# A change to a kernel

A Trainium2 kernel in Tile. Each change is traced through the code before it is run; then its result is given, and at the end why.

## The inputs

From the reference program:

~~~python
kernel_name = 'mk_adj_resnorm_d2_adj_512_c99611'
def setup_inputs(seed: int = 0):
    np.random.seed(seed)
    _w = jnp.asarray
    def _rec_inputs():
        import jax
        import jax.numpy as jnp
        _gk = jax.random.key(seed)
        x = -0.0002928 + 1 * jax.random.normal(jax.random.fold_in(_gk, 1), (128, 128, 512), jnp.float32)
        _a = jax.random.bernoulli(jax.random.fold_in(_gk, 2), 0.125, (128, 128, 128))
        adj = _a
        return x, adj
    x, adj = _rec_inputs()
    def _L0_gnn_setup():
        import jax, jax.numpy as jnp
        import numpy as np
        QUERY_DIM = 512
        HEADS = 4
        DIM_HEAD = 64
        INNER = HEADS * DIM_HEAD
        B, N = (4, 2048)
        key = jax.random.key(seed)
        ks = jax.random.split(key, 6)
        s = 1.0 / np.sqrt(QUERY_DIM)
        x = jax.random.normal(ks[0], (B, N, QUERY_DIM), dtype=jnp.float32)
        adjacency_mask = jax.random.randint(ks[1], (B, N, N), 0, 2) > 0
        Wq = jax.random.normal(ks[2], (QUERY_DIM, INNER), dtype=jnp.float32) * s
        Wk = jax.random.normal(ks[3], (QUERY_DIM, INNER), dtype=jnp.float32) * s
        Wv = jax.random.normal(ks[4], (QUERY_DIM, INNER), dtype=jnp.float32) * s
        Wo = jax.random.normal(ks[5], (INNER, QUERY_DIM), dtype=jnp.float32) * (1.0 / np.sqrt(INNER))
        bo = jnp.zeros((QUERY_DIM,), dtype=jnp.float32)
        return {'x': x, 'adjacency_mask': adjacency_mask, 'Wq': Wq, 'Wk': Wk, 'Wv': Wv, 'Wo': Wo, 'bo': bo}
    _L0_gnn_all = _L0_gnn_setup()
    _L0_gnn_in = {k: v for k, v in _L0_gnn_all.items() if k in ('Wq', 'Wk', 'Wv', 'Wo', 'bo', )}
    del _L0_gnn_all
    def _L1_gnn_setup():
        import jax, jax.numpy as jnp
        import numpy as np
        EMB = 512
        HEADS = 8
        HEAD_DIM = 64
        INNER = HEADS * HEAD_DIM
        B, S = (2, 2048)
        SCALE = HEAD_DIM ** (-0.5)
        MIN_SCORE = -1000000000.0
        LN_EPS = 1e-05
        key = jax.random.key(seed)
        ks = jax.random.split(key, 6)
        x = jax.random.normal(ks[0], (B, S, EMB), dtype=jnp.float32)
        graph_mask = jax.random.uniform(ks[1], (B, S, S)) < 0.05
        gamma = jnp.ones((EMB,), jnp.float32)
        beta = jnp.zeros((EMB,), jnp.float32)
        w_qkv = jax.random.normal(ks[2], (3 * INNER, EMB), jnp.float32) * EMB ** (-0.5)
        w_out = jax.random.normal(ks[3], (EMB, INNER), jnp.float32) * INNER ** (-0.5)
        b_out = jnp.zeros((EMB,), jnp.float32)
        return {'x': x, 'graph_mask': graph_mask, 'gamma': gamma, 'beta': beta, 'w_qkv': w_qkv, 'w_out': w_out, 'b_out': b_out}
    _L1_gnn_all = _L1_gnn_setup()
    _L1_gnn_in = {k: v for k, v in _L1_gnn_all.items() if k in ('gamma', 'beta', 'w_qkv', 'w_out', 'b_out', )}
    del _L1_gnn_all
    return {
        "x": x,
        "adj": adj,
        "L0_gnn_Wq": _L0_gnn_in["Wq"],
        "L0_gnn_Wk": _L0_gnn_in["Wk"],
        "L0_gnn_Wv": _L0_gnn_in["Wv"],
        "L0_gnn_Wo": _L0_gnn_in["Wo"],
        "L0_gnn_bo": _L0_gnn_in["bo"],
        "L1_gnn_gamma": _L1_gnn_in["gamma"],
        "L1_gnn_beta": _L1_gnn_in["beta"],
        "L1_gnn_w_qkv": _L1_gnn_in["w_qkv"],
        "L1_gnn_w_out": _L1_gnn_in["w_out"],
        "L1_gnn_b_out": _L1_gnn_in["b_out"],
    }
~~~

## The kernel

This version passes the check below.

~~~python
from contextlib import ExitStack
import numpy as np
import concourse.bass as bass
import concourse.tile as tile
from concourse import mybir
from concourse._compat import with_exitstack
from concourse.masks import make_identity
F32 = mybir.dt.float32
U8 = mybir.dt.uint8
AF = mybir.ActivationFunctionType
ALU = mybir.AluOpType
AX = mybir.AxisListType
PSUM = bass.MemoryType.PSUM
P = 128
D = 64
G = 2
EPS = 1e-5
NEG0 = -float(np.finfo(np.float32).max)
NEG1 = -1e9
SCALE = D ** -0.5
@with_exitstack
def kernel_body(ctx: ExitStack, tc: tile.TileContext, x, adj, wq, wk, wv, wo, bo,
                            gamma, beta, w_qkv, w_out, b_out, out):
    nc = tc.nc
    B, N, E = x.shape
    KC = E // P
    NG = B // G
    T = G * N
    INNER = (wq.shape[1], w_out.shape[1])
    HEADS = (INNER[0] // D, INNER[1] // D)
    const = ctx.enter_context(tc.tile_pool(name="const", bufs=1))
    one = ctx.enter_context(tc.tile_pool(name="one", bufs=1))
    two = ctx.enter_context(tc.tile_pool(name="two", bufs=2))
    three = ctx.enter_context(tc.tile_pool(name="three", bufs=3))
    six = ctx.enter_context(tc.tile_pool(name="six", bufs=6))
    dram = ctx.enter_context(tc.tile_pool(name="dram", bufs=2, space=bass.MemoryType.DRAM))
    ps_mm = ctx.enter_context(tc.tile_pool(name="ps_mm", bufs=4, space=PSUM))
    ps_st = ctx.enter_context(tc.tile_pool(name="ps_st", bufs=1, space=PSUM))
    ctx.enter_context(tc.manual_schedule())
    def mm_tile(name):
        return ps_mm.tile([P, 512], F32, tag="mm", name=name)
    later = []
    def flush():
        while later:
            later.pop(0)()
    R, M = {}, {}
    spare = []
    def spare_rows(pool, tag, n):
        rows_n = pool.tile([P, n, E], F32, tag=tag, name=f"raw_{tag}_{len(spare)}")
        spare.extend(rows_n[:, i] for i in range(n))
    for i in range(4):
        spare_rows(six, "r", 2)
    for tag, n in (("qk1", 4), ("v1", 2), ("xT1", 2)):
        spare_rows(one, tag, n)
    def load(g):
        if g >= NG:
            return
        R[g] = six.tile([P, G, E], F32, tag="r", name=f"r_{g}")
        M[g] = six.tile([P, G, N], U8, tag="m", name=f"m_{g}")
        nc.sync.dma_start(R[g], x[g * G:(g + 1) * G].rearrange("b n e -> n b e"))
        nc.sync.dma_start(M[g], adj[g * G:(g + 1) * G].rearrange("b i j -> i b j"))
    load(0)
    ident = const.tile([P, P], F32, name="ident")
    make_identity(nc, ident)
    eye = const.tile([P, P], U8, name="eye")
    nc.vector.tensor_copy(eye, ident)
    mhalf = const.tile([P, 4], F32, name="mhalf")
    nc.gpsimd.memset(mhalf, -0.5)
    HF = INNER[0] // 2
    w0 = const.tile([P, KC, 2, 3, HF], F32, name="w0")
    ws0 = const.tile([P, 3, KC // 2, 3, HF], F32, name="ws0")
    for i, w in enumerate((wq, wk, wv)):
        for h in range(2):
            nc.sync.dma_start(w0[:, :, h, i, :], w[:, h * HF:(h + 1) * HF].rearrange("(c p) f -> p c f", p=P))
    nc.scalar.activation(w0[:, :, :, 0, :], w0[:, :, :, 0, :], AF.Copy, scale=SCALE)
    load(1)
    wo0 = const.tile([P, INNER[0] // P, E], F32, name="wo0")
    nc.sync.dma_start(wo0, wo.rearrange("(c p) f -> p c f", p=P))
    bias0 = const.tile([P, E], F32, name="bias0")
    nc.sync.dma_start(bias0, bo[None, :].to_broadcast([P, E]))
    bias1 = const.tile([P, E], F32, name="bias1")
    nc.sync.dma_start(bias1, b_out[None, :].to_broadcast([P, E]))
    w1 = const.tile([P, KC, 3 * INNER[1]], F32, name="w1")
    wo1 = const.tile([P, INNER[1] // P, E], F32, name="wo1")
    gb_raw = const.tile([2 * KC, P], F32, name="gb_raw")
    gb = const.tile([P, 2 * KC], F32, name="gb")
    setup = []
    def load_transposed(dst, src, name, scaled=0):
        rows, cols = src.shape
        raws = []
        for r in range(rows // P):
            raw = spare.pop(0)
            nc.sync.dma_start(raw, src[r * P:(r + 1) * P, :])
            raws.append(raw)
        def part(r):
            raw = raws[r]
            pt = mm_tile(f"{name}t_{r}")
            for c in range(cols // P):
                nc.tensor.transpose(pt[:, c * P:(c + 1) * P], raw[:, c * P:(c + 1) * P], ident)
            to = dst[:, :, r * P:(r + 1) * P]
            pt = pt.rearrange("p (c f) -> p c f", f=P)
            if r * P < scaled:
                nc.scalar.activation(to, pt, AF.Copy, scale=SCALE)
            elif r % 2:
                nc.scalar.copy(to, pt)
            else:
                nc.vector.tensor_copy(to, pt)
        setup.extend(lambda r=r: part(r) for r in range(rows // P))
    nc.sync.dma_start(gb_raw[:KC], gamma.rearrange("(c p) -> c p", p=P))
    nc.sync.dma_start(gb_raw[KC:], beta.rearrange("(c p) -> c p", p=P))
    def turn_gamma_beta():
        pt = mm_tile("gb_t")
        nc.tensor.transpose(pt[:, :2 * KC], gb_raw, ident[:2 * KC, :2 * KC])
        nc.vector.tensor_copy(gb, pt[:, :2 * KC])
    I1 = INNER[1]
    KH = KC // 2
    w1qk = w1[:, :, :2 * I1].rearrange("p c (t h f) -> p c t h f", t=2, h=2)
    w1v = w1[:, :, 2 * I1:].rearrange("p c (h f) -> p c h f", h=2)
    wsqk = const.tile([P, 3, KH, 2, I1 // 2], F32, name="wsqk")
    wsv = const.tile([P, 3, KH, I1 // 2], F32, name="wsv")
    def weight_sums():
        for w, ws in ((w1qk, wsqk), (w1v, wsv)):
            for c in range(KH):
                if w is w1qk:
                    b11, b12 = w[:, c, :, 0], w[:, c, :, 1]
                    b21, b22 = w[:, KH + c, :, 0], w[:, KH + c, :, 1]
                else:
                    b11, b12 = w[:, c, 0], w[:, c, 1]
                    b21, b22 = w[:, KH + c, 0], w[:, KH + c, 1]
                combine(b11, b12, b21, b22, ws[:, 0, c], ws[:, 1, c], ws[:, 2, c])
    def combine(b11, b12, b21, b22, t2, t3, t4):
        nc.vector.tensor_sub(t3, b22, b12)
        nc.vector.tensor_sub(b12, b12, b11)
        nc.vector.tensor_sub(t2, b22, b12)
        nc.vector.tensor_sub(t4, b21, t2)
    def weight_sums_0():
        combine(*(w0[:, c:c + KH, h].rearrange("p c t f -> p c (t f)") for c in (0, KH) for h in range(2)),
                *(ws0[:, i].rearrange("p c t f -> p c (t f)") for i in range(3)))
    WSO = tuple(const.tile([P, 3, i // P // 2, E // 2], F32, name=f"wso{l}") for l, i in enumerate(INNER))
    def weight_sums_out(l):
        hk = INNER[l] // P // 2
        w = (wo0, wo1)[l]
        combine(*(w[:, c:c + hk, h * E // 2:(h + 1) * E // 2] for c in (0, hk) for h in range(2)),
                *(WSO[l][:, i] for i in range(3)))
    weight_sums_0()
    load_transposed(w1, w_qkv, "w_qkv", scaled=INNER[1])
    setup.append(turn_gamma_beta)
    setup.append(weight_sums)
    setup.append(lambda: weight_sums_out(0))
    load_transposed(wo1, w_out, "w_out")
    setup.append(lambda: weight_sums_out(1))
    WO = (wo0, wo1)
    RATIO, XT, QK, V, QKV = {}, {}, {}, {}, {}
    def put(t, name):
        scr = dram.tile(list(t.shape), F32, tag=name.split("_")[0], name=name)
        nc.sync.dma_start(scr, t)
        return scr
    def fetch(dst, scr):
        src = scr.rearrange("(a r) q x -> r q a x", r=32)
        for q in range(4):
            nc.sync.dma_start(dst[32 * q:32 * q + 32], src[:, q])
    SCR, RAW = {}, {}
    def turn(l, g):
        if not 0 <= g < NG:
            return
        t = one.tile([P, 4, G * KC * 32], F32, tag="turned_in", name=f"turned{l}_{g}")
        for b in range(G):
            nc.vector.transpose(t.rearrange("p a (b c i) -> p a b c i", b=G, c=KC)[:, :, b],
                                R[g][:, b].rearrange("p (c a i) -> p a c i", a=4, i=32))
        SCR[l] = put(t, f"scr{l}_{g}")
    def arrive(l, g):
        if not 0 <= g < NG:
            return
        RAW[l] = one.tile([P, 4, G, KC, 32], F32, tag="raw", name=f"raw{l}_{g}")
        fetch(RAW[l].rearrange("p a b c i -> p a (b c i)"), SCR[l])
    def first_transposed():
        xT = XT[0, 0] = one.tile([P, KC, T], F32, tag="xT0", name="xT0_0")
        for b in range(G):
            pt = mm_tile(f"xt_{b}")
            for c in range(KC):
                nc.tensor.transpose(pt[:, c * N:(c + 1) * N], R[0][:, b, c * P:(c + 1) * P], ident)
            (nc.scalar.copy, nc.vector.tensor_copy)[b](xT[:, :, b * N:(b + 1) * N],
                                                       pt.rearrange("p (c n) -> p c n", c=KC))
        sums(0, 0)
    def in_order(g):
        if not 0 <= g < NG:
            return
        xT = XT[0, g] = one.tile([P, KC, T], F32, tag="xT0", name=f"xT0_{g}")
        for b in range(G):
            nc.scalar.copy(xT[:, :, b * N:(b + 1) * N].rearrange("p c (a j) -> p a c j", a=4),
                           RAW[0][:, :, b])
        sums(0, g)
    def finish(g):
        if not 0 <= g < NG:
            return
        raw = RAW[1]
        xT = XT[1, g] = one.tile([P, KC, T], F32, tag="xT1", name=f"xT1_{g}")
        for c in range(KC):
            nc.scalar.activation(xT[:, c, :].rearrange("p (b a j) -> p b a j", b=G, a=4),
                                 raw[:, :, :, c, :].rearrange("p a b j -> p b a j"),
                                 AF.Identity, bias=gb[:, KC + c:KC + c + 1], scale=gb[:, c:c + 1])
        sums(1, g)
    def sums(l, g):
        xs = XS[l, g] = one.tile([P, 4, KH, N], F32, tag=f"xs{l}", name=f"xs{l}_{g}")
        halves_sums(xs, XT[l, g].rearrange("p (h c) (b n) -> p b h c n", h=2, b=2))
    def halves_sums(xs, a):
        s1, s2, s3, s4 = (xs[:, i] for i in range(4))
        for o, a0, a1, op in ((s1, a[:, 1, 0], a[:, 1, 1], ALU.add),
                              (s2, s1, a[:, 0, 0], ALU.subtract),
                              (s4, a[:, 0, 1], s2, ALU.subtract),
                              (s3, a[:, 0, 0], a[:, 1, 0], ALU.subtract)):
            nc.gpsimd.tensor_tensor(o, a0, a1, op=op)
    XS, ACC, EV = {}, {}, {}
    INTO = {1: ("a", True), 2: ("c", True), 6: ("a", False), 5: ("f", True), 7: ("a", False),
            4: ("a", False), 3: ("f", False)}
    def product(kind, g, i):
        if not 0 <= g < NG:
            return
        xT = XT[1, g].rearrange("p (h c) (b n) -> p b h c n", h=2, b=2)
        xs = XS[1, g]
        left = {1: xT[:, 0, 0], 2: xT[:, 0, 1], 3: xs[:, 3], 4: xT[:, 1, 1], 5: xs[:, 0],
                6: xs[:, 1], 7: xs[:, 2]}[i]
        w, ws = (w1qk, wsqk) if kind == "qk" else (w1v, wsv)
        def right(c):
            return {1: lambda: w[:, c, :, 0] if kind == "qk" else w[:, c, 0],
                    2: lambda: w[:, KH + c, :, 0] if kind == "qk" else w[:, KH + c, 0],
                    3: lambda: w[:, KH + c, :, 1] if kind == "qk" else w[:, KH + c, 1],
                    4: lambda: ws[:, 2, c], 5: lambda: w[:, c, :, 1] if kind == "qk" else w[:, c, 1],
                    6: lambda: ws[:, 0, c], 7: lambda: ws[:, 1, c]}[i]()
        which, first = INTO[i]
        if first and which == "c":
            ACC[kind, which] = mm_tile(f"{kind}{which}_{g}")
        elif first:
            ACC[kind, which] = ps_st.tile([P, 512], F32, tag=which, name=f"{kind}{which}_{g}")
        acc = ACC[kind, which]
        if kind == "qk":
            todo = [(acc[:, (t * 2 + j) * P:(t * 2 + j + 1) * P], right(c)[:, t, j * P:(j + 1) * P],
                     left[:, c], c) for t in range(2) for j in range(2) for c in range(KH)]
        else:
            todo = [(acc[:, :I1 // 2], left[:, c], right(c), c) for c in range(KH)]
        for n, (o, lhsT, rhs, c) in enumerate(todo):
            nc.tensor.matmul(o, lhsT, rhs, start=first and n == 0, stop=n == len(todo) - 1,
                             skip_group_check=True)
        taken(kind, g, i, acc)
    def taken(kind, g, i, acc):
        if i == 1:
            if kind == "qk":
                QK[1, g] = one.tile([P, 2 * I1 // P, T], F32, tag="qk1", name=f"qk1_{g}")
            else:
                V[1, g] = one.tile([P, G, I1], F32, tag="v1", name=f"v1_{g}")
        n = 512 if kind == "qk" else I1 // 2
        src = acc[:, :n]
        def whole(b, h):
            if kind == "qk":
                return QK[1, g].rearrange("p (t h j) n -> p t h j n", t=2, h=2)[:, :, h, :, b * N:(b + 1) * N]
            return V[1, g][:, b, h * n:(h + 1) * n]
        def like(ap, b, h):
            return ap.rearrange("p (t j n) -> p t j n", t=2, j=2) if kind == "qk" else ap
        if i in (1, 5, 6):
            e = one.tile([P, 512], F32, tag=f"e{i}", name=f"e{kind}{i}_{g}")[:, :n]
            EV[kind, i] = e
            nc.scalar.copy(e, src)
        elif i == 4:
            nc.scalar.copy(whole(1, 0), like(src, 1, 0))
        elif i in (2, 3, 7):
            b, h, e = {2: (0, 0, 1), 3: (0, 1, 6), 7: (1, 1, 5)}[i]
            nc.vector.tensor_add(whole(b, h), like(src, b, h), like(EV[kind, e], b, h))
    def product_0(g, *which):
        if not 0 <= g < NG:
            return
        xT = XT[0, g].rearrange("p (h c) (b n) -> p b h c n", h=2, b=2)
        xs = XS[0, g]
        for i in which:
            left = {1: xT[:, 0, 0], 2: xT[:, 0, 1], 3: xs[:, 3], 4: xT[:, 1, 1], 5: xs[:, 0],
                    6: xs[:, 1], 7: xs[:, 2]}[i]
            right = {1: w0[:, :KH, 0], 2: w0[:, KH:, 0], 3: w0[:, KH:, 1], 4: ws0[:, 2],
                     5: w0[:, :KH, 1], 6: ws0[:, 0], 7: ws0[:, 1]}[i]
            bank, first = INTO[i]
            if i == 1:
                QKV[g] = two.tile([P, G, 2, 3, P], F32, tag="qkv0", name=f"qkv0_{g}")
            if first and bank == "c":
                ACC[0, bank] = mm_tile(f"c0_{g}")
            elif first:
                ACC[0, bank] = ps_st.tile([P, 512], F32, tag=f"{bank}0", name=f"{bank}0_{g}")
            acc = ACC[0, bank]
            todo = [(t, c) for t in range(3) for c in range(KH)]
            for n, (t, c) in enumerate(todo):
                lhsT, rhs = (right[:, c, t], left[:, c]) if t < 2 else (left[:, c], right[:, c, t])
                nc.tensor.matmul(acc[:, t * P:(t + 1) * P], lhsT, rhs, start=first and n == 0,
                                 stop=n == len(todo) - 1, skip_group_check=True)
            src = acc[:, :3 * P]
            def whole(b, h):
                return QKV[g][:, b, h].rearrange("p t n -> p (t n)")
            if i in (1, 5, 6):
                EV[0, i] = one.tile([P, 3 * P], F32, tag=f"e0_{i}", name=f"e0_{i}_{g}")
                nc.scalar.copy(EV[0, i], src)
            elif i == 4:
                nc.scalar.copy(whole(1, 0), src)
            else:
                b, h, e = {2: (0, 0, 1), 3: (0, 1, 6), 7: (1, 1, 5)}[i]
                nc.vector.tensor_add(whole(b, h), src, EV[0, e])
    def out_product(l, g, *which):
        if not 0 <= g < NG:
            return
        aT, so = AT[l, g], SO[l, g]
        hk = INNER[l] // P // 2
        w, ws = WO[l], WSO[l]
        EH = E // 2
        for i in which:
            left = {1: aT[:, 0, :hk], 2: aT[:, 0, hk:], 3: so[:, 3], 4: aT[:, 1, hk:], 5: so[:, 0],
                    6: so[:, 1], 7: so[:, 2]}[i]
            right = {1: w[:, :hk, :EH], 2: w[:, hk:, :EH], 3: w[:, hk:, EH:], 4: ws[:, 2],
                     5: w[:, :hk, EH:], 6: ws[:, 0], 7: ws[:, 1]}[i]
            bank, first = INTO[i]
            if first and bank == "c":
                ACC["o", bank] = mm_tile(f"oc{l}_{g}")
            elif first:
                ACC["o", bank] = ps_st.tile([P, 512], F32, tag=(bank, f"{bank}0")[l], name=f"o{bank}{l}_{g}")
            acc = ACC["o", bank][:, :EH]
            for c in range(hk):
                nc.tensor.matmul(acc, left[:, c], right[:, c], start=first and c == 0, stop=c == hk - 1,
                                 skip_group_check=True)
            b, h = {1: (0, 0), 2: (0, 0), 6: (0, 1), 3: (0, 1), 5: (1, 1), 7: (1, 1), 4: (1, 0)}[i]
            part = R[g][:, b, h * EH:(h + 1) * EH]
            nc.vector.tensor_add(part, acc, part)
    SM, SUM, NMAX, PT, AT, SO = {}, {}, {}, {}, {}, {}
    def members(k):
        s, b = divmod(k, G)
        return [(l, g, b) for l, g in ((0, s - 1), (1, s - 3)) if 0 <= g < NG]
    def scores(k):
        both = members(k)
        made = []
        for l, g, b in both:
            H_ = HEADS[l]
            ps = [mm_tile(f"sc{l}_{g}_{b}_{s}").rearrange("p (k n) -> p k n", n=N) for s in range(2)]
            t = slice(b * N, (b + 1) * N)
            for h in range(H_):
                r = slice((h % 2) * D, (h % 2 + 1) * D)
                if l == 0:
                    q_, k_ = (QKV[g][r, b, h // 2, i, :] for i in range(2))
                else:
                    q_, k_ = (QK[1, g][r, i * H_ // 2 + h // 2, t] for i in range(2))
                nc.tensor.matmul(ps[h % 2][:, h // 2, :], q_, k_, start=True, stop=True)
            made.append((l, g, b, ps))
        return made
    def with_self(g):
        if 0 <= g < NG:
            nc.vector.tensor_tensor(M[g], M[g], eye[:, None, :].to_broadcast([P, G, N]), op=ALU.max)
    def masked(made, layer):
        for l, g, b, ps in made:
            if l != layer:
                continue
            K = HEADS[l] // 2
            mask = M[g][:, b, :]
            sm = two.tile([P, 2, K, N], F32, tag=f"sm{l}", bufs=1, name=f"sm{l}_{g}_{b}")
            nc.gpsimd.memset(sm, (NEG0, NEG1)[l])
            for s in range(2):
                nc.vector.copy_predicated(sm[:, s], mask[:, None, :].to_broadcast([P, K, N]),
                                          ps[s][:, :K, :])
            nmax = three.tile([P, 2, K], F32, tag=f"nmax{l}", name=f"nmax{l}_{g}_{b}")
            nc.vector.tensor_reduce(nmax, sm, AX.X, ALU.max, negate=True)
            total = three.tile([P, 2, K], F32, tag=f"total{l}", name=f"total{l}_{g}_{b}")
            SM[l, g, b], SUM[l, g, b], NMAX[l, g, b] = sm, total, nmax
    def exps(l, k):
        b = k % G
        g = k // G - (1, 3)[l]
        if not 0 <= g < NG:
            return
        K = HEADS[l] // 2
        sm, nmax, total = SM[l, g, b], NMAX.pop((l, g, b)), SUM[l, g, b]
        for s in range(2):
            for k in range(K):
                nc.scalar.activation(sm[:, s, k, :], sm[:, s, k, :], AF.Exp, bias=nmax[:, s, k:k + 1],
                                     accum_out=total[:, s, k:k + 1])
    def normalised(k):
        for l, g, b in members(k):
            K = HEADS[l] // 2
            sm = SM[l, g, b]
            rec = three.tile([P, 2, K], F32, tag=f"rec{l}", name=f"rec{l}_{g}_{b}")
            nc.vector.reciprocal(rec, SUM.pop((l, g, b)))
            nc.gpsimd.tensor_tensor(sm, sm, rec[:, :, :, None].to_broadcast([P, 2, K, N]),
                                    op=ALU.mult)
    def blocks(k):
        both = members(k)
        if not both:
            return
        slots = {0: (0, HEADS[0]), 1: (HEADS[0], HEADS[0] + HEADS[1])}
        t = one.tile([P, 4, sum(HEADS), 32], F32, tag="turned", name=f"turned_{k}")
        pT = one.tile([P, 4, sum(HEADS), 32], F32, tag="pT", bufs=2, name=f"pT_{k}")
        for l, g, b in both:
            lo, hi = slots[l]
            sm = SM.pop((l, g, b)).rearrange("p s k (q r) -> p q (s k) r", r=32)
            nc.vector.transpose(t[:, :, lo:hi, :], sm)
            PT[l, g, b] = pT[:, :, lo:hi, :]
        lo, hi = slots[both[0][0]][0], slots[both[-1][0]][1]
        t, pT = (u[:, :, lo:hi, :].rearrange("p a h i -> p a (h i)") for u in (t, pT))
        SCR["p"] = pT, put(t, f"scrp{hi - lo}_{k}")
    def probs_arrive(k):
        if members(k):
            fetch(*SCR["p"])
    def attend(s):
        for l, g in ((0, s - 2), (1, s - 4)):
            if not 0 <= g < NG:
                continue
            K = HEADS[l] // 2
            aT = AT[l, g] = one.tile([P, G, K, N], F32, tag=f"aT{l}", name=f"aT{l}_{g}")
            for b in range(G):
                pT = PT.pop((l, g, b))
                if l == 1 or b == 0:
                    pm = mm_tile(f"av{l}_{g}_{b}").rearrange("p (k n) -> p k n", n=N)
                for h in range(HEADS[l]):
                    i, kk = h % 2, h // 2
                    o = pm[i * D:(i + 1) * D, (b * K if l == 0 else 0) + kk, :]
                    v = (QKV[g][:, b, kk, 2, i * D:(i + 1) * D] if l == 0
                         else V[1, g][:, b, h * D:(h + 1) * D])
                    nc.tensor.matmul(o.rearrange("p (a r) -> p a r", r=32), v, pT[:, :, i * K + kk, :],
                                     start=True, stop=True)
                if l == 1:
                    nc.scalar.copy(aT[:, b], pm)
                elif b == G - 1:
                    nc.scalar.copy(aT.rearrange("p b k n -> p (b k) n"), pm)
    def out_sums(l, g):
        if not 0 <= g < NG:
            return
        K = HEADS[l] // 2
        so = SO[l, g] = one.tile([P, 4, K // 2, N], F32, tag=("so", "xs0")[l], name=f"so{l}_{g}")
        halves_sums(so, AT[l, g].rearrange("p b (h c) n -> p b h c n", h=2))
    def addend(l, g):
        if not 0 <= g < NG:
            return
        if l == 1:
            for b in range(G):
                nc.scalar.activation(R[g][:, b], R[g][:, b], AF.Copy, scale=RATIO[g][:, b:b + 1])
        nc.gpsimd.tensor_tensor(R[g], R[g], (bias0, bias1)[l][:, None, :].to_broadcast([P, G, E]),
                                op=ALU.add)
    MV = {}
    def stats(l, g, b):
        if not 0 <= g < NG:
            return
        if b == 0:
            MV[l, g] = two.tile([P, G, nc.vector.BN_AGGR_DIM], F32, tag="mv", name=f"mv{l}_{g}")
        st = three.tile([P, nc.vector.BN_STATS_DIM], F32, tag="st", name="st")
        nc.vector.bn_stats(st, R[g][:, b])
        nc.vector.bn_aggr(MV[l, g][:, b], st)
        if b == G - 1:
            roots(l, g)
    def roots(l, g):
        mv = MV[l, g]
        n = 2 - l
        ve = two.tile([P, 2, G], F32, tag="ve", name=f"ve{l}_{g}")
        nc.gpsimd.tensor_scalar_add(ve[:, 0], mv[:, :, 1], EPS)
        if l == 0:
            nc.gpsimd.tensor_scalar(ve[:, 1], mv[:, :, 1], 1.0 + EPS, EPS * EPS, op0=ALU.mult,
                                    op1=ALU.add)
        root = two.tile([P, 2, G], F32, tag="root", name=f"root{l}_{g}")
        nc.gpsimd.tensor_tensor(root[:, :n].rearrange("p i b -> p (i b)"),
                                ve[:, :n].rearrange("p i b -> p (i b)"), mhalf[:, :n * G], op=ALU.pow)
        if l == 0:
            ratio = RATIO[g] = three.tile([P, G], F32, tag="ratio", bufs=5, name=f"ratio_{g}")
            nc.gpsimd.tensor_tensor(ratio, ve[:, 1], root[:, 1], op=ALU.mult)
            nc.gpsimd.tensor_tensor(ratio, ratio, root[:, 0], op=ALU.mult)
            later.append(lambda: norms_0(g, mv, root))
        else:
            shift = two.tile([P, G], F32, tag="shift", name=f"shift_{g}")
            nc.gpsimd.tensor_tensor(shift, mv[:, :, 0], root[:, 0], op=ALU.mult)
            nc.gpsimd.tensor_scalar_mul(shift, shift, -1.0)
            later.append(lambda: norms_1(g, shift, root))
    def norms_0(g, mv, root):
        for b in range(G):
            nc.vector.tensor_scalar(R[g][:, b], R[g][:, b], mv[:, b, 0:1], root[:, 1, b:b + 1],
                                    op0=ALU.subtract, op1=ALU.mult)
    def norms_1(g, shift, root):
        for b in range(G):
            nc.scalar.activation(R[g][:, b], R[g][:, b], AF.Identity, bias=shift[:, b:b + 1],
                                 scale=root[:, 0, b:b + 1])
        nc.sync.dma_start(out[g * G:(g + 1) * G].rearrange("b n e -> n b e"), R[g])
    def step(s):
        def p(kind, *which, g=s - 2):
            for i in which:
                product(kind, g, i)
            if setup:
                setup.pop(0)()
        k = 2 * s
        if s:
            load(s + 1)
        made = scores(k)
        masked(made, 0)
        masked(made, 1)
        exps(0, k)
        addend(0, s - 2)
        with_self(s - 2)
        p("qk", 4, g=s - 3)
        product_0(s, 1)
        attend(s)
        exps(1, k)
        out_sums(0, s - 2)
        product_0(s, 5)
        p("", g=-1)
        product_0(s, 2)
        addend(1, s - 4)
        p("", g=-1)
        out_product(0, s - 2, 1, 5, 2)
        normalised(k)
        out_product(0, s - 2, 6)
        product_0(s, 6)
        p("", g=-1)
        out_product(0, s - 2, 3)
        stats(0, s - 2, 0)
        out_product(0, s - 2, 7)
        product_0(s, 3)
        p("", g=-1)
        out_product(0, s - 2, 4)
        product_0(s, 7)
        stats(0, s - 2, 1)
        p("v", 1, 5, g=s - 3)
        blocks(k)
        product_0(s, 4)
        p("v", 2, g=s - 3)
        flush()
        turn(1, s - 2)
        arrive(1, s - 2)
        probs_arrive(k)
        k += 1
        made = scores(k)
        masked(made, 0)
        p("v", 6, g=s - 3)
        out_sums(1, s - 4)
        out_product(1, s - 4, 1)
        exps(0, k)
        masked(made, 1)
        p("v", 3, g=s - 3)
        exps(1, k)
        out_product(1, s - 4, 5, 2)
        p("v", 7, g=s - 3)
        out_product(1, s - 4, 6)
        p("v", 4, g=s - 3)
        normalised(k)
        finish(s - 2)
        turn(0, s + 1)
        blocks(k)
        out_product(1, s - 4, 3)
        stats(1, s - 4, 0)
        out_product(1, s - 4, 7)
        arrive(0, s + 1)
        probs_arrive(k)
        p("qk", 1)
        p("qk", 5)
        out_product(1, s - 4, 4)
        stats(1, s - 4, 1)
        p("qk", 2)
        p("qk", 6)
        in_order(s + 1)
        flush()
        p("qk", 3, 7)
    first_transposed()
    for s in range(NG + 4):
        step(s)
    assert not setup
_INS = ['x', 'adj', 'L0_gnn_Wq', 'L0_gnn_Wk', 'L0_gnn_Wv', 'L0_gnn_Wo', 'L0_gnn_bo', 'L1_gnn_gamma',
        'L1_gnn_beta', 'L1_gnn_w_qkv', 'L1_gnn_w_out', 'L1_gnn_b_out']
_OUTS = [((128, 128, 512), 'float32')]
def kernel(**inputs):
    import numpy as _np
    import concourse.bacc as _bacc
    import concourse.tile as _tile
    from concourse import mybir as _mybir
    from concourse.bass_utils import run_bass_kernel_spmd as _run
    nc = _bacc.Bacc("TRN2", target_bir_lowering=False, num_devices=1)
    arrays, args = {}, []
    for name in _INS:
        a = _np.ascontiguousarray(inputs[name])
        arrays[f"in_{name}_dram"] = a
        args.append(nc.dram_tensor(f"in_{name}_dram", a.shape, _mybir.dt.from_np(a.dtype), kind="ExternalInput").ap())
    for i, (shape, dtype) in enumerate(_OUTS):
        dt = _mybir.dt.from_np(_np.dtype(dtype))
        args.append(nc.dram_tensor(f"out_{i}_dram", shape, dt, kind="ExternalOutput").ap())
    with _tile.TileContext(nc) as tc:
        kernel_body(tc, *args)
    r = _run(nc, [arrays], core_ids=[0])
    got = tuple(r.results[0][f"out_{i}_dram"] for i in range(len(_OUTS)))
    return got[0]
~~~

## The check

Each version is built for the chip and then run in the instruction-level simulator with its race detector on. The run must end, and the outputs must be finite and agree with the reference within bounds. A version can fail by a data race, a semaphore race, a deadlock, NaN or inf, wrong values, a read of memory that it has not written, or a refusal by the build. The simulator fills memory that was never written with NaN and refuses most reads of bytes that still belong to an earlier tile. Tile gives a tile its slot at its first write; tiles of one tag take their slots in the order in which the code first writes them, while other ready work may be reordered; a deadlock over slots is found when the kernel is built.

## Change 1, to the kernel above

~~~diff
--- before.py
+++ after.py
@@ -380,21 +380,25 @@
             nc.vector.reciprocal(rec, SUM.pop((l, g, b)))
             nc.gpsimd.tensor_tensor(sm, sm, rec[:, :, :, None].to_broadcast([P, 2, K, N]),
                                     op=ALU.mult)
-    def blocks(k):
+    def blocks(k, *layers):
         both = members(k)
         if not both:
             return
         slots = {0: (0, HEADS[0]), 1: (HEADS[0], HEADS[0] + HEADS[1])}
-        t = one.tile([P, 4, sum(HEADS), 32], F32, tag="turned", name=f"turned_{k}")
-        pT = one.tile([P, 4, sum(HEADS), 32], F32, tag="pT", bufs=2, name=f"pT_{k}")
+        if 0 in layers:
+            SCR["t"] = (one.tile([P, 4, sum(HEADS), 32], F32, tag="turned", name=f"turned_{k}"),
+                        one.tile([P, 4, sum(HEADS), 32], F32, tag="pT", bufs=2, name=f"pT_{k}"))
+        t, pT = SCR["t"]
         for l, g, b in both:
-            lo, hi = slots[l]
-            sm = SM.pop((l, g, b)).rearrange("p s k (q r) -> p q (s k) r", r=32)
-            nc.vector.transpose(t[:, :, lo:hi, :], sm)
-            PT[l, g, b] = pT[:, :, lo:hi, :]
-        lo, hi = slots[both[0][0]][0], slots[both[-1][0]][1]
-        t, pT = (u[:, :, lo:hi, :].rearrange("p a h i -> p a (h i)") for u in (t, pT))
-        SCR["p"] = pT, put(t, f"scrp{hi - lo}_{k}")
+            if l in layers:
+                lo, hi = slots[l]
+                sm = SM.pop((l, g, b)).rearrange("p s k (q r) -> p q (s k) r", r=32)
+                nc.vector.transpose(t[:, :, lo:hi, :], sm)
+                PT[l, g, b] = pT[:, :, lo:hi, :]
+        if 1 in layers:
+            lo, hi = slots[both[0][0]][0], slots[both[-1][0]][1]
+            t, pT = (u[:, :, lo:hi, :].rearrange("p a h i -> p a (h i)") for u in (t, pT))
+            SCR["p"] = pT, put(t, f"scrp{hi - lo}_{k}")
     def probs_arrive(k):
         if members(k):
             fetch(*SCR["p"])
@@ -455,20 +459,21 @@
         root = two.tile([P, 2, G], F32, tag="root", name=f"root{l}_{g}")
         nc.gpsimd.tensor_tensor(root[:, :n].rearrange("p i b -> p (i b)"),
                                 ve[:, :n].rearrange("p i b -> p (i b)"), mhalf[:, :n * G], op=ALU.pow)
+        shift = two.tile([P, G], F32, tag="shift", name=f"shift{l}_{g}")
+        nc.gpsimd.tensor_tensor(shift, mv[:, :, 0], root[:, n - 1], op=ALU.mult)
+        nc.gpsimd.tensor_scalar_mul(shift, shift, -1.0)
         if l == 0:
             ratio = RATIO[g] = three.tile([P, G], F32, tag="ratio", bufs=5, name=f"ratio_{g}")
             nc.gpsimd.tensor_tensor(ratio, ve[:, 1], root[:, 1], op=ALU.mult)
             nc.gpsimd.tensor_tensor(ratio, ratio, root[:, 0], op=ALU.mult)
-            later.append(lambda: norms_0(g, mv, root))
+            later.append(lambda: norms_0(g, mv, shift, root))
         else:
-            shift = two.tile([P, G], F32, tag="shift", name=f"shift_{g}")
-            nc.gpsimd.tensor_tensor(shift, mv[:, :, 0], root[:, 0], op=ALU.mult)
-            nc.gpsimd.tensor_scalar_mul(shift, shift, -1.0)
             later.append(lambda: norms_1(g, shift, root))
-    def norms_0(g, mv, root):
-        for b in range(G):
-            nc.vector.tensor_scalar(R[g][:, b], R[g][:, b], mv[:, b, 0:1], root[:, 1, b:b + 1],
-                                    op0=ALU.subtract, op1=ALU.mult)
+    def norms_0(g, mv, shift, root):
+        nc.vector.tensor_scalar(R[g][:, 0], R[g][:, 0], mv[:, 0, 0:1], root[:, 1, 0:1],
+                                op0=ALU.subtract, op1=ALU.mult)
+        nc.scalar.activation(R[g][:, 1], R[g][:, 1], AF.Identity, bias=shift[:, 1:2],
+                             scale=root[:, 1, 1:2])
     def norms_1(g, shift, root):
         for b in range(G):
             nc.scalar.activation(R[g][:, b], R[g][:, b], AF.Identity, bias=shift[:, b:b + 1],
@@ -497,25 +502,25 @@
         product_0(s, 5)
         p("", g=-1)
         product_0(s, 2)
-        addend(1, s - 4)
         p("", g=-1)
         out_product(0, s - 2, 1, 5, 2)
         normalised(k)
+        addend(1, s - 4)
         out_product(0, s - 2, 6)
         product_0(s, 6)
         p("", g=-1)
+        blocks(k, 0)
         out_product(0, s - 2, 3)
+        p("v", 1, g=s - 3)
+        out_product(0, s - 2, 7)
         stats(0, s - 2, 0)
-        out_product(0, s - 2, 7)
+        p("v", 5, g=s - 3)
         product_0(s, 3)
-        p("", g=-1)
         out_product(0, s - 2, 4)
+        stats(0, s - 2, 1)
+        p("v", 2, g=s - 3)
         product_0(s, 7)
-        stats(0, s - 2, 1)
-        p("v", 1, 5, g=s - 3)
-        blocks(k)
-        product_0(s, 4)
-        p("v", 2, g=s - 3)
+        blocks(k, 1)
         flush()
         turn(1, s - 2)
         arrive(1, s - 2)
@@ -528,19 +533,19 @@
         out_product(1, s - 4, 1)
         exps(0, k)
         masked(made, 1)
+        product_0(s, 4)
+        exps(1, k)
         p("v", 3, g=s - 3)
-        exps(1, k)
         out_product(1, s - 4, 5, 2)
         p("v", 7, g=s - 3)
-        out_product(1, s - 4, 6)
+        out_product(1, s - 4, 6, 3)
         p("v", 4, g=s - 3)
         normalised(k)
+        turn(0, s + 1)
         finish(s - 2)
-        turn(0, s + 1)
-        blocks(k)
-        out_product(1, s - 4, 3)
+        out_product(1, s - 4, 7)
         stats(1, s - 4, 0)
-        out_product(1, s - 4, 7)
+        blocks(k, 0, 1)
         arrive(0, s + 1)
         probs_arrive(k)
         p("qk", 1)
~~~

### Trace

1. The hunks, in order.
 - `blocks` takes `*layers`. The `turned` and `pT` tiles are made when 0 is in `layers` and kept in `SCR["t"]`. The put happens when 1 is in `layers`.
 - `roots` computes `shift` for both layers (tag `shift`, two slots) with `root[:, n - 1]`. `norms_0` puts batch 1 on ScalarE.
 - First half of `step`: `addend(1, s - 4)` moves behind `normalised(k)`. `blocks(k, 0)` comes early and `blocks(k, 1)` late. Layer 1's `v` products 1, 5 and 2 are interleaved with `out_product(0, s - 2, ...)` (PSUM tags `a`, `f`). `product_0(s, 4)` leaves this half.
 - Second half: `product_0(s, 4)` follows `masked(made, 1)`. `out_product(1, ...)` 6 and 3 join, 7 moves, `turn(0, s + 1)` precedes `finish(s - 2)`, and `blocks(k, 0, 1)` comes late.

2. Does split `blocks` put unwritten columns? At s=1, `members(2)` holds only layer 0 (g=0), so `blocks(k, 0)` writes heads 0:4. `blocks(k, 1)` then takes lo, hi = 0, 4. At s=3, k=6, both layers exist: 0:4 are written early, 4:12 late, and the put covers 0:12. At s=65 only layer 1 remains (g=62). The call with 0 still makes the tiles, and the put covers 4:12. All put columns are written in each case.

3. Can `SCR["t"]` be stale? Every k calls with 0 before or together with 1, under the same `members(k)`. `turn` uses the integer keys 0 and 1, so no key is overwritten. The single `turned` slot is next written after the earlier put, whose reads need nothing later. Closed.

4. Is `shift` right for layer 0? With l=0, n=2 and `root[:, n - 1]` is `root[:, 1]`, the column `norms_0` multiplies by. `root * x - mean * root` equals `(x - mean) * root`. With l=1, n=1 and the column is 0, as before. Bias and scale are `[P, 1]` SBUF operands, which the Trainium skill (ScalarE: Activation LUTs) allows. The lambda takes the `shift` of its own call and is flushed in the same half step. The arithmetic stands.

5. Do the moved `stats` calls see finished rows? `out_product` adds 1, 2 (0,0) and 6, 3 (0,1) to batch 0, and 5, 7 (1,1) and 4 (1,0) to batch 1. In both layers `stats(.., 0)` follows 3, and `stats(.., 1)` follows 4. `addend(1, s - 4)` still precedes `out_product(1, s - 4, 1)`. Nothing wrong there.

6. Is the setup list still consumed in time? It holds 12 + 1 + 1 + 1 + 4 + 1 = 20 entries. First-half calls of `p` before: `qk` 4, four empty, `v` 1,5 and `v` 2, seven. After: `qk` 4, three empty, `v` 1, `v` 5, `v` 2, seven. The second half still has eight calls. Twenty are gone during s=1, before layer 1's weights are used at s=2.

7. Which PSUM slots do the interleaved groups share? `ps_mm` has four slots of one 2 KiB bank, and `ps_st` is `bufs=1` with tags `a`, `f`, `a0`, `f0`: eight banks, all of PSUM. The users:
 - `product` takes `tag=which`, so `a` and `f`.
 - `product_0` takes `tag=f"{bank}0"`, so `a0` and `f0`.
 - `out_product` takes `tag=(bank, f"{bank}0")[l]`, so layer 0 takes `a`, `f` and layer 1 takes `a0`, `f0`.
 `INTO` sends products 1, 6, 7 and 4 to bank `a`, with only product 1 making the tile, and 5 and 3 to `f`.

8. Run tag `a` in the first half of s=3. `out_product(0, 1, 1, 5, 2)` makes `oa0_1` in the only `a` slot with product 1. `out_product(0, 1, 6)` continues it. After `out_product(0, s - 2, 3)` comes `p("v", 1, g=s - 3)`, with g=0: `ACC[kind, which] = ps_st.tile([P, 512], F32, tag=which, ...)`, the tile `va_0` of tag `a`. Its first matmul needs that slot.

9. Is `oa0_1` finished then? No. The next line is `out_product(0, s - 2, 7)`, which reads `acc = ACC["o", bank][:, :EH]` under key `("o", "a")`, still `oa0_1`, and accumulates with `start=False`. `out_product(0, s - 2, 4)` does the same later, and each is followed by a VectorE `tensor_add` from that tile. The release of `oa0_1` depends on all of these accessors. They stand after the `va_0` matmul on TensorE, and `tc.manual_schedule()` keeps the written order. The Trainium skill (TensorE: Matmul & The Clock Gate) states that matmuls start and end in program order; only LDWEIGHTS may be pulled ahead. So `va_0` waits for the release, and the release waits for matmuls queued behind `va_0`.

10. Could a second slot or a guard break this cycle? The tag has one slot, and the distinct dictionary keys `("o", "a")` and `("v", "a")` do not separate banks. In the old order `out_product(0, s - 2, 4)` came before `p("v", 1, 5, g=s - 3)`, which let the slot pass over. For s=0..2, `product` returns at g<0 and no cycle arises. At s=3 both g=1 and g=0 are valid, and this repeats up to s=65.

11. Tag `f` in the same half: `out_product` 5 and 3 are done before `p("v", 5)`. That slot passes over properly.

12. Tag `a0` with the moved `product_0(s, 4)`: at s=4, `a0_4` gets products 1, 6 and 7 in the first half. In the second half `out_product(1, s - 4, 1)` with g=0 makes `oa1_0` of tag `a0`, before `product_0(s, 4)` has accumulated into `a0_4`. `oa1_0` needs the slot while the last use of `a0_4` stands behind it on TensorE. This is a second cycle of the same form, for s=4..63.

13. Operand lifetimes of the late `product_0(s, 4)`: its left side is `xT[:, 1, 1]` and its right side is `ws0[:, 2]`. `out_sums(1, s - 4)` retakes tag `xs0`, which product 4 does not read, and `in_order(s + 1)` comes later. No stale operand arises.

14. Weighing: the split put and the ScalarE half of the norm hold. The `a` cycle at s=3 is certain in the fixed order and comes first, with the `a0` cycle at s=4 behind it. Wrong values or a stale read would need the slot to be granted, which its release forbids. The forecast is a deadlock over PSUM slots, found as the kernel is built.

Verdict before the run: it deadlocks (chance of passing: 3 in 100).

### Result

The version deadlocked.

~~~text
DeadlockException: Deadlock detected!
Tile va_0_902 (needed by I-903, InstMatmult from kernel.py::242) is waiting for a slot of tag 'a' of pool 'ps_st' (bufs=1); all of that tag's slots are held by oa0_1_872.
If the tiles on a line above must be live at the same time, raise bufs= for their tag or give some of them another tag.
  line 582, in kernel: with _tile.TileContext(nc) as tc:
~~~

## Trying a fix

Step 9 found it: `va_0_902`, needed by matmul I-903, waits for the only `ps_st` slot of tag `a`, held by `oa0_1_872` until `out_product(0, s - 2, 4)`. Step 12 names the twin on `a0`; both new tiles must start after the old tile's product 4.

~~~diff
--- before.py
+++ after.py
@@ -512,5 +512,4 @@
         blocks(k, 0)
         out_product(0, s - 2, 3)
-        p("v", 1, g=s - 3)
         out_product(0, s - 2, 7)
         stats(0, s - 2, 0)
@@ -519,4 +518,5 @@
         out_product(0, s - 2, 4)
         stats(0, s - 2, 1)
+        p("v", 1, g=s - 3)
         p("v", 2, g=s - 3)
         product_0(s, 7)
@@ -531,5 +531,4 @@
         p("v", 6, g=s - 3)
         out_sums(1, s - 4)
-        out_product(1, s - 4, 1)
         exps(0, k)
         masked(made, 1)
@@ -537,5 +536,5 @@
         exps(1, k)
         p("v", 3, g=s - 3)
-        out_product(1, s - 4, 5, 2)
+        out_product(1, s - 4, 1, 5, 2)
         p("v", 7, g=s - 3)
         out_product(1, s - 4, 6, 3)
~~~

Tag `a` now passes from `out_product` 4 to `v` 1, and `a0` from `product_0(s, 4)` to `out_product` 1. `v` 5 before `v` 1 is harmless: it uses tag `f` and `e5`, while `v` 2 still follows `v` 1. The setup count stays at seven and eight calls per half, and no PSUM is added. The remaining risk is a race hidden behind the deadlock in the split `blocks` or `norms_0`; the recounted slot orders show none. Chance of passing: 90 in 100.

The patched version passed the check.

The run confirms that both reorderings together build and pass; the patched version was not run on a chip. Neither reordering was tested alone, so the `a0` one is not proven necessary by a run. The patch cures the fault and gives up two placements of change 1: `v` 1 inside the `out_product(0, ...)` group, and `out_product(1, s - 4, 1)` ahead of `product_0(s, 4)`. The forecast's "seven and eight calls per half" is wrong: the second half has nine.

## Why change 1 failed

The deciding rule comes from the code and the build's message. With `bufs=1`, the first write of the next tile of a tag waits for the last use of the tile before it, so no use of that earlier tile may wait behind this write. Here the matmuls of `out_product` 7 and 4 into `oa0_1` stood behind it on TensorE. Before the change, `out_product(0, s - 2, 4)` stood ahead of `p("v", 1, 5, g=s - 3)`, and `product_0(s, 4)` ahead of `out_product(1, s - 4, 1)`, which protected both tags.

On a chip. The build stops while the instructions are being ordered, so no program exists and nothing reaches a chip.

The trace in hindsight. Steps 8 and 9 decided it. Step 6 is false where it says "The second half still has eight calls": `p` is called nine times there (`v` 6, 3, 7, 4 and `qk` 1, 5, 2, 6, then 3,7). With seven in the first half that makes 16 per step, so the 20 entries still run out during s=1. Step 9 took the meaning of `tc.manual_schedule()` from its name, and the result fits it. The `a0` cycle of step 12 follows from the code but was not reached by a run. The patched version does not have it, since `product_0(s, 4)` there precedes `out_product(1, s - 4, 1, 5, 2)`.

To carry over. For each tag of a pool, take the tile that must give up its slot when a new tile is first written. List its remaining reads and writes on every engine, and check that none of them waits behind that first write. Interleaved accumulating products on a one-slot PSUM tag are one case of this.
